# A change to a kernel

A Trainium2 kernel in raw Bass for eight cores. Each change is traced through the code before it is run; then its result is given, and at the end why.

## The inputs

From the reference program:

~~~python
kernel_name = 'mk_sandwich_d1_jaxref_2048_fb4429'
def setup_inputs(seed: int = 0):
    np.random.seed(seed)
    _w = jnp.asarray
    def _L0_attn_setup():
        import jax, jax.numpy as jnp
        import numpy as np
        DIM = 2048
        HEADS = 32
        WINDOW = 8
        B = 4
        N = 197
        def _local_mask(w, n):
            i = jnp.arange(n)[:, None]
            j = jnp.arange(n)[None, :]
            d = jnp.abs(i - j).astype(jnp.float32)
            in_win = (j >= i - w) & (j < i + w)
            return jnp.where(in_win, (w - d / 2.0) / w, 0.0)
        key = jax.random.key(seed)
        k1, k2, k3, k4 = jax.random.split(key, 4)
        x = jax.random.normal(k1, (B, N, DIM), dtype=jnp.float32)
        qkv_w = jax.random.normal(k2, (3 * DIM, DIM), dtype=jnp.float32) * 0.02
        proj_w = jax.random.normal(k3, (DIM, DIM), dtype=jnp.float32) * 0.02
        proj_b = jax.random.normal(k4, (DIM,), dtype=jnp.float32) * 0.02
        return {'x': x, 'qkv_w': qkv_w, 'proj_w': proj_w, 'proj_b': proj_b}
    _L0_attn_in = _L0_attn_setup()
    def _L0_ffn_setup():
        import jax, jax.numpy as jnp
        import numpy as np
        D_IN = 2048
        D_OUT = 2048
        EPS = 1e-05
        key = jax.random.key(seed)
        k_x, k_w = jax.random.split(key)
        x = jax.random.normal(k_x, (8, 2048, D_IN), dtype=jnp.float32)
        weight = jax.random.normal(k_w, (D_OUT, D_IN), dtype=jnp.float32)
        gamma = jnp.ones((D_OUT,), dtype=jnp.float32)
        beta = jnp.zeros((D_OUT,), dtype=jnp.float32)
        ln_weight = jnp.ones((D_IN,), dtype=jnp.float32)
        ln_bias = jnp.zeros((D_IN,), dtype=jnp.float32)
        return {'x': x, 'weight': weight, 'gamma': gamma, 'beta': beta, 'ln_weight': ln_weight, 'ln_bias': ln_bias}
    _L0_ffn_in = _L0_ffn_setup()
    _d = {
        "L0_attn_x": _L0_attn_in["x"],
        "L0_attn_qkv_w": _L0_attn_in["qkv_w"],
        "L0_attn_proj_w": _L0_attn_in["proj_w"],
        "L0_attn_proj_b": _L0_attn_in["proj_b"],
        "L0_ffn_weight": _L0_ffn_in["weight"],
        "L0_ffn_gamma": _L0_ffn_in["gamma"],
        "L0_ffn_beta": _L0_ffn_in["beta"],
        "L0_ffn_ln_weight": _L0_ffn_in["ln_weight"],
        "L0_ffn_ln_bias": _L0_ffn_in["ln_bias"],
    }
    _x0 = _d["L0_attn_x"]
    _d["L0_attn_x"] = jax.random.normal(jax.random.fold_in(jax.random.key(seed), 1), (1, 8192, 2048), dtype=_x0.dtype)
    del _x0
    return _d
~~~

## The kernel

This version passes the check below. Parts that the changes do not touch are left out, as marked.

~~~python
import numpy as np
import ml_dtypes
import concourse.bass as bass
import concourse.mybir as mybir
from concourse.bass_utils import run_bass_kernel_spmd
F32 = mybir.dt.float32
BF16 = mybir.dt.bfloat16
FP8 = mybir.dt.float8e4
U8 = mybir.dt.uint8
AF = mybir.ActivationFunctionType
ALU = mybir.AluOpType
AX = mybir.AxisListType
D = 2048
HD = 64
NCORES = 8
OWN = 1024
HALO = 8
NT = 8
TOK = OWN + 2 * HALO
# ... lines 20 to 22 left out
BAND = WRAP + 16
# ... lines 24 to 28 left out
NB = 512
HALFW = 8 * NB
FULLW = 16 * NB
VROW = 8 * 128
V_ITEMS = ([(0, vt) for vt in range(8)] + [(0, 8)] + [(1, vt) for vt in range(8)]
           + [(2, vt) for vt in range(8)] + [(2, 8)] + [(3, vt) for vt in range(8)])
STEPS = 64
ACT_APPLIES = (0, 5, 7)
LEAD = 1
FFN0 = 1 + NT - LEAD
# ... lines 39 to 44 stand in the diff
        self.sem = nc.alloc_semaphore(name)
        self.n = 0
    def on(self, inst):
        self.n += 1
        inst.then_inc(self.sem, 1)
        return self.n
def build_program():
    nc = bass.Bass("TRN2", target_bir_lowering=False)
    x_hbm = nc.dram_tensor("x_shard", [OWN + 2 * HALO, D], F32, kind="ExternalInput").ap()
    qk_strips = nc.dram_tensor("qk_strips", [32, 128, 16, 128], F32, kind="ExternalInput").ap()
    v_w = nc.dram_tensor("v_w", [4, 4, 128, 4 * NB], F32, kind="ExternalInput").ap()
    proj_wt = nc.dram_tensor("proj_wt", [4, 4, 128, 4 * NB], F32, kind="ExternalInput").ap()
# ... lines 57 to 65 left out
    def sem(name):
        return nc.alloc_semaphore(name)
    base = (nc.sbuf_base + 63) // 64 * 64
    at_small = base
    at_attn = at_small + 2624
# ... lines 71 to 74 left out
    at_f = at_v + 16 * VROW * 2
    size_f = 69760
    nc.alloc_sbuf_tensor("arena", [128, at_f + size_f - nc.sbuf_base], U8)
    def place(name, cols, dtype, at, rows=128):
        return nc.alloc_sbuf_tensor_at(name, [rows, cols], dtype, offset=at)
    ident = place("identb", 128, BF16, at_small)
    tst = place("tst", NT * 16, F32, at_small + 512)
    amaxc = place("amaxc", 32, F32, at_small + 1024)
    bnst = place("bnst", 9 * 24, F32, at_small + 1152)
    mv = place("mv", 9 * 4, F32, at_small + 2016)
    soft = place("soft", 48, F32, at_small + 2176)
    scalev = place("scalev", 1, F32, at_small + 2368)
    colmax = place("colmax", 1, F32, at_small + 2400)
    srow = place("srow", 1, F32, at_small + 2432, rows=1)
    epsv = place("epsv", 1, F32, at_small + 2464)
    eps2 = place("eps2", 1, F32, at_small + 2496)
# ... lines 91 to 98 stand in the diff
    xbuf4 = place("xbuf4", D, F32, at_f + 40960)
    xhalo = place("xhalo", D, F32, at_f + 51840, rows=2 * HALO)
    lnbf = place("lnbf", 2 * D, BF16, at_wp + 24576)
    lnT = place("lnT", 16 * TOK, BF16, at_lnT)
    VTOK = place("VTOK", 16 * VROW, BF16, at_v)
    Wf = place("Wf", 16 * VROW * 2, FP8, at_v)
    fwstage = place("fwstage", 2 * HS, F32, at_f)
    wbf = place("wbf", 4 * D, BF16, at_f + 8192)
# ... lines 107 to 109 left out
    VH = place("VH", D, BF16, at_f + 36352, rows=2 * HALO)
    wrapb = place("wrapb", NT * WRAP, BF16, at_f + 40448)
    KTz = place("KTz", 4 * TOK, BF16, at_f + 40960)
    vhal = place("vhal", NB, F32, at_f + 49280, rows=64)
# ... lines 114 to 120 left out
    junk = place("junk", D, BF16, at_f + 65536)
# ... lines 122 to 125 left out
    gam = place("gam", D, F32, at_wp)
    bet = place("bet", D, F32, at_wp + 8192)
# ... lines 128 to 130 left out
    xnT4 = attnT[:].rearrange("p (m c s) -> p m s c", c=128, s=4)
# ... lines 132 to 135 left out
    banks = [nc.alloc_psum_tensor(f"bank{i}", [128, NB], F32) for i in range(8)]
    vbanks = banks[0:4]
    tpx = [banks[4][:].bitcast(BF16), banks[5][:].bitcast(BF16)]
    qkbanks = banks[0:3]
    sbanks = banks[3:5]
    obanks = [banks[5], banks[6]]
    mbanks = [banks[7], banks[2], banks[0], banks[1], banks[3], banks[4], banks[5], banks[6]]
    ident_in_sem = sem("ident_in")
    consts = sem("consts")
    var_ready = sem("x_var_ready")
# ... lines 146 to 151 stand in the diff
    tx_v = sem("x_evacuated_v")
    tx_s = sem("x_evacuated_s")
    vq_in = [sem(f"v_w_quarter_in{i}") for i in range(4)]
    vw_in = [sem(f"v_w_in{ng}") for ng in range(1, 4)]
    tile_mm = sem("v_tile_mm")
    v_evv = sem("v_evacuated_v")
    v_evs = sem("v_evacuated_s")
    v_half = sem("v_halos_half_copied")
    d_clear = sem("d_cleared")
    vb_in = [sem(f"v_shifted_in{i}") for i in range(3)]
    def xs(u):
        slot = (u - 1) % 5
        if u == 0:
            return xhalo[:]
        return xbuf[:, slot * D:(slot + 1) * D] if slot < 3 else (xbuf3 if slot == 3 else xbuf4)[:]
    def x_rows(u):
        return 2 * HALO if u == 0 else 128
# ... lines 169 to 175 left out
    def x_evac(u, half):
        src = tpx[half].rearrange("p (k c) -> p k c", c=128)
        parts = [(0, 0, 8), (8, 8 + OWN, 8)] if u == 0 else [(0, 8 + 128 * (u - 1), 128)]
        return [(lnT3[:, half * 8:(half + 1) * 8, do:do + wd], src[:, :, so:so + wd]) for so, do, wd in parts]
    def v_evac(n):
        ng, vt = V_ITEMS[n]
# ... lines 182 to 199 left out
    centred = sem("centred")
# ... lines 201 to 241 left out
    def done_groups(G, half):
        return [n for n in range(5 * STEPS // 4) if step(G) and (16 * n + 15) // 10 == 2 * G + half]
# ... lines 244 to 246 left out
    def fw_strip(i):
        return ffn_wt[(i // 2) * 128:(i // 2 + 1) * 128, (i % 2) * HS:(i % 2 + 1) * HS]
    def fw_slot(i):
        return fwstage[:, (i % 2) * HS:(i % 2 + 1) * HS]
    def fw_sign(i):
        return Wf[:, (i // 2) * 2 * VROW + (i % 2) * HS:(i // 2) * 2 * VROW + (i % 2 + 1) * HS]
    lead = [("p", t_, ng) for t_, ng in ((0, 0), (0, 1), (1, 0), (1, 1), (2, 0), (2, 1), (0, 2), (1, 2), (2, 2), (0, 3))]
    rest = [("p", t_, ng) for t_ in range(LEAD, NT) for ng in range(4) if ("p", t_, ng) not in lead]
    ffn = [("f", t_, ng) for t_ in range(NT) for ng in range(4)]
    order = lead + rest + ffn
    gidx = {g: i for i, g in enumerate(order)}
    early = [(i, kc) for i in range(4) for kc in range(14)] + [(i, 14) for i in range(4)]
# ... lines 259 to 262 left out
    bank_mm = sem("t_bank_mm")
    evacd = sem("t_evacd")
# ... lines 265 to 283 left out
    y_in = [sem("t_y_in0"), sem("t_y_in1")]
    f_made = sem("t_f_made")
    last_made = sem("t_last_made")
    last_sq = sem("t_last_sq")
    last_y = sem("t_last_y")
    last_mean = sem("t_last_mean")
    last_centred = sem("t_last_centred")
    last_out = sem("t_last_out")
    f_sq = sem("t_f_sq")
    f_bias = sem("t_f_bias")
# ... lines 294 to 299 stand in the diff
    s_own = Count(nc, "s_own")
    def sc(t_, i, n=1):
        return tst[:, t_ * 16 + i:t_ * 16 + i + n]
    def at(t_):
        return abuf[:, (t_ % 3) * D:(t_ % 3 + 1) * D]
    def xb(t_):
        return xnb[:, (t_ % 2) * D:(t_ % 2 + 1) * D]
    def xt(t_):
# ... lines 308 to 312 left out
    def ft(t_):
        return fbuf[:, (t_ % 3) * D:(t_ % 3 + 1) * D]
    def yt(t_):
        return ybuf[:, (t_ % 2) * D:(t_ % 2 + 1) * D]
    def bank(i):
        return mbanks[i % NBANK][:]
    def block(ap, ng):
        return ap[:, ng * NB:(ng + 1) * NB]
# ... lines 321 to 323 left out
    def job(j):
        return 0 <= j < NT
    with nc.Block() as blk:
        @blk.sync
        def _(q):
            q.dma_start(out=xhalo[0:8, :], in_=x_hbm[0:8, :]).then_inc(x_in[0], 16)
            q.dma_start(out=xhalo[8:16, :], in_=x_hbm[OWN + HALO:OWN + 2 * HALO, :]).then_inc(x_in[0], 16)
# ... lines 331 to 341 left out
            def shift_v(ph):
                if ph >= 3:
                    q.wait_ge(o_mm, 2 * (ph - 2))
                done, to = vb_in[ph % 3], VB4[:, ph % 3]
                for a in range(4):
                    q.dma_start(out=to[32 * a + 16:32 * a + 32], in_=VTOK4[32 * a + 16:32 * a + 32, ph]).then_inc(done, 16)
                for a in range(3):
                    q.dma_start(out=to[32 * a:32 * a + 16], in_=VTOK4[32 * a + 32:32 * a + 48, ph]).then_inc(done, 16)
                q.dma_start(out=to[96:112, 0:7, :], in_=VTOK4[0:16, ph, 1:8, :]).then_inc(done, 16)
                q.dma_start(out=to[96:112, 7, :], in_=VH3[:, ph, :]).then_inc(done, 16)
# ... lines 352 to 364 left out
            def turn(j):
                q.wait_ge(xn_blk, j + 1)
                for a in range(2):
                    for b in range(4):
                        to, of = word_blocks(j, a, b)
                        q.dma_start(out=to, in_=of).then_inc(xn_low[j], 16)
            def load_y(t_):
                q.wait_ge(y_out, 16 * (t_ + 1))
                if t_ >= 2:
                    q.wait_ge(out_made, t_ - 1)
                q.dma_start(out=yt(t_), in_=y_hbm[128 * t_:128 * t_ + 128, :]).then_inc(y_in[t_ % 2], 16)
# ... lines 376 to 382 left out
            q.wait_ge(bank_mm, gidx[("p", NT - 1, 0)] + 1)
            q.dma_start(out=gam[:], in_=bias_bc[1]).then_inc(gb_in[0], 16)
            q.dma_start(out=bet[:], in_=bias_bc[2]).then_inc(gb_in[1], 16)
            turn(4)
            q.wait_ge(bank_mm, gidx[("p", NT - 1, 3)] + 1)
# ... lines 388 to 393 left out
            for t_ in range(3, NT):
                load_y(t_)
            for ng in range(4):
                q.wait_ge(out_made, NT + ng)
                q.dma_start(out=block(out_hbm[OWN - 128:OWN, :], ng), in_=block(ft(NT - 1), ng)).then_inc(last_out, 16)
            q.wait_ge(last_out, 64)
        @blk.gpsimd
        def _(g_):
# ... lines 402 to 408 stand in the diff
            def load_v(ng):
                g_.dma_start(out=vwbf[:, (ng % 2) * FULLW:(ng % 2 + 1) * FULLW].rearrange("p (q c) -> p q c", q=4),
                             in_=v_w[ng].rearrange("q p c -> p q c")).then_inc(vw_in[ng - 1], 16)
            def load_strip(n):
                if n >= 4:
                    g_.wait_ge(group_mm, 5 * (n // 2 - 1))
                g_.dma_start(out=wslot(n), in_=qk_strips[n // 2 + 16 * (n % 2)].rearrange("p k c -> p (k c)")
                             ).then_inc(qk_in[n % 4], 16)
            def load_proj(ng):
                g_.dma_start(out=Wp[:, ng * FULLW:(ng + 1) * FULLW].rearrange("p (q c) -> p q c", q=4),
                             in_=proj_wt[ng].rearrange("q p c -> p q c")).then_inc(wp_in[ng], 16)
            def wrap(H):
                g_.wait_ge(masked, H + 1)
                first = g_own.on(g_.tensor_add(ws4(H), ts4(H)[:, :, :, 0:WRAP], four(wrapb, H, WRAP)))
                g_.wait_ge(g_own.sem, first)
                g_.tensor_add(ws4(H)[:, :, :, 0:16], ws4(H)[:, :, :, 0:16], ts4(H)[:, :, :, WRAP:BAND]).then_inc(wrapped, 1)
# ... lines 425 to 437 left out
            g_.memset(Dm[:], 0.0).then_inc(d_clear, 1)
            g_.wait_ge(tile_mm, 9)
# ... lines 440 to 442 left out
            g_.wait_ge(tile_mm, 17)
# ... lines 444 to 448 left out
            g_.wait_ge(mask_in[1], 16)
            def centre(H):
                g_.wait_ge(maxed, H + 1)
                g_.tensor_add(ws3(H), ws3(H), each(neg_max(H))).then_inc(centred, 1)
            def norm(H):
                g_.wait_ge(recip, H + 1)
                if H >= 2:
                    g_.wait_ge(turned, H - 1)
                g_.tensor_mul(pns(H).rearrange("p (u c) -> p u c", c=WRAP), ws3(H), each(rtotal(H))).then_inc(normed, 1)
# ... lines 458 to 467 left out
            g_.wait_ge(group_mm, 75)
            g_.dma_start(out=lnw[:], in_=lnwb_bc[0]).then_inc(lnp_in[0], 16)
            g_.dma_start(out=lnb[:], in_=lnwb_bc[1]).then_inc(lnp_in[1], 16)
            wrap(PAIRS - 2)
            centre(PAIRS - 2)
            g_.wait_ge(group_mm, 5 * STEPS // 4)
# ... lines 474 to 477 left out
            g_.dma_start(out=xre[:], in_=x_hbm[HALO:HALO + 128, :]).then_inc(xre_in, 16)
            centre(PAIRS - 1)
            norm(PAIRS - 1)
            def xn_high_blocks(c):
                g_.wait_ge(xn_blk, c + 1)
                for a in range(2, 4):
                    for b in range(4):
                        to, of = word_blocks(c, a, b)
                        g_.dma_start(out=to, in_=of).then_inc(xn_high[c], 16)
            def store_y(j):
                g_.dma_start(out=y_hbm[128 * j:128 * j + 128, :], in_=at(j)).then_inc(y_out, 16)
            for s_ in range(1, SLOTS + 1):
                j, c = s_ - 1, s_ - 2
                if job(j - 1):
                    g_.wait_ge(xre_in, 16 * min(j + 1, NT))
                    if j >= 2:
                        g_.wait_ge(y_out, 16 * (j - 1))
                    store_y(j - 1)
                if s_ == 3:
                    g_.wait_ge(col_max, 1)
                    g_.tensor_reduce(srow[0:1, :], colmax[:], axis=AX.C, op=ALU.max).then_inc(all_max, 1)
                if job(c):
                    xn_high_blocks(c)
                if job(j):
                    g_.wait_ge(y_made, j + 1)
                    if j + 1 < NT:
                        g_.dma_start(out=xre[:], in_=x_hbm[HALO + 128 * (j + 1):HALO + 128 * (j + 2), :]
                                     ).then_inc(xre_in, 16)
                u = s_ - FFN0 - 1
                if 0 <= u < NT - 1:
                    g_.wait_ge(out_made, u + 1)
                    g_.dma_start(out=out_hbm[128 * u:128 * u + 128, :], in_=ft(u)).then_inc(out_done[u % 3], 16)
            for i in range(3):
                g_.wait_ge(out_done[i], 16 * len(range(i, NT - 1, 3)))
        @blk.tensor
        def _(t):
            def x_transposes(u):
                t.wait_ge(*x_applied(u))
                rows = x_rows(u)
                for half in range(2):
                    if u:
                        t.wait_ge(tx_v if half == 0 else tx_s, u)
                    for k8 in range(8):
                        kc = half * 8 + k8
                        last = t.transpose(tpx[half][:, k8 * 128:k8 * 128 + rows],
                                           ls(u)[0:rows, kc * 128:(kc + 1) * 128], ident[0:rows, 0:rows])
                    last.then_inc(half_tx, 1)
# ... lines 525 to 527 left out
            def v_part(n, i):
                v_tile(n, 4 * i, 4 * i + 4)
            def v_tile(n, k0, k1):
# ... lines 531 to 539 left out
                for kc in range(k0, k1):
                    last = t.matmul(vbanks[n % 4][:], lnT[:, kc * TOK + 128 * vt:kc * TOK + 128 * vt + 128],
                                    vwbf[:, (ng % 2) * FULLW + kc * NB:(ng % 2) * FULLW + (kc + 1) * NB],
                                    start=(kc == 0), stop=(kc == 15))
                if k1 == 16:
                    last.then_inc(tile_mm, 1)
            def v_halos(n):
# ... lines 547 to 551 left out
                for k8 in range(8):
                    for q in range(4):
                        kc = q // 2 * 8 + k8
                        last = t.matmul(vbanks[n % 4][32 * q:32 * q + 2 * HALO, :],
                                        lnT[:, kc * TOK + OWN:kc * TOK + OWN + 2 * HALO],
                                        vwbf[:, (q % 2) * FULLW + kc * NB:(q % 2) * FULLW + (kc + 1) * NB],
                                        start=(k8 == 0), stop=(k8 == 7))
                last.then_inc(tile_mm, 1)
            def qk(n0, n1):
                for n in range(n0, n1):
                    gg, kc = divmod(n, 16)
                    ph, gi = divmod(gg, 5)
                    is_k, c0, wd = groups[gi]
                    if kc == 0:
# ... lines 566 to 575 left out
                    last = t.matmul(qkbanks[gg % 3][:, 0:wd],
                                    wslot(2 * ph + is_k)[:, kc * 128:(kc + 1) * 128],
                                    lnT[:, kc * TOK + c0:kc * TOK + c0 + wd],
                                    start=(kc == 0), stop=(kc == 15))
                    if kc == 15:
                        last.then_inc(group_mm, 1)
            def scores_ready(H):
# ... lines 583 to 587 left out
                elif H == 0:
                    t.wait_ge(*v_evacuated(31))
            def scores(H):
                ph, b0 = H // 2, 4 * (H % 2)
                for i in range(4):
                    for a in range(4):
                        c0 = 128 * (b0 + i) + 32 * a
                        last = t.matmul(sbanks[H % 2][32 * a:32 * a + 32, 2 * BAND * i:2 * BAND * (i + 1)],
                                        qt(ph)[:, c0:c0 + 32], ktz(ph)[:, :, c0:c0 + BAND], start=True, stop=True)
                last.then_inc(score_mm, 1)
# ... lines 598 to 604 left out
            def values(H):
# ... lines 606 to 608 left out
                for i in range(4):
                    b = 4 * (H % 2) + i
                    for half, rows in ((0, VTOK4[:, ph, b, :]), (1, VB4[:, ph % 3, b, :])):
                        for h in range(2):
                            last = t.matmul(out[64 * h:64 * h + 64, i, :, 16 * half:16 * half + 16],
                                            rows[:, 64 * h:64 * h + 64],
                                            probs[:, :, 2 * i + h, 16 * half:16 * half + 16], start=True, stop=True)
                last.then_inc(o_mm, 1)
            def tail_mm(i, k0, k1):
                stage, t_, ng = order[i]
                for kc in range(k0, k1):
                    if i < 5 and kc in (0, 14, 15):
                        t.wait_ge(o_ev, 2 * max(kc + 1, 14))
                    if kc == 0:
                        if stage == "p" and t_ < 3:
                            t.wait_ge(wp_in[ng], 16)
                        if i >= NBANK:
                            t.wait_ge(evacd, i - NBANK + 1)
                        elif i == 1 or i == 3:
                            t.wait_ge(k_ev, 45 + k_through[i + 1])
                        elif i == 2:
                            t.wait_ge(q_ev, 32)
                        elif i == 7:
                            t.wait_ge(o_ev, PAIRS)
                        elif i == 4 or i == 5:
                            t.wait_ge(masked, PAIRS + i - 5)
                        elif i == 6:
                            t.wait_ge(o_ev, PAIRS - 1)
                    rhs = (Wp[:, (ng * 16 + kc) * NB:(ng * 16 + kc + 1) * NB] if stage == "p"
                           else Wf[:, kc * 2 * VROW + ng * NB:kc * 2 * VROW + (ng + 1) * NB])
                    lhs = attnT4[:, t_, kc, :] if stage == "p" else xnT4[:, 4 * t_ + kc // 4, kc % 4, :]
                    last = t.matmul(bank(i), lhs, rhs,
# ... lines 641 to 651 stand in the diff
            v_part(1, 1)
            v_part(2, 0)
            v_part(2, 1)
            x_transposes(4)
            v_part(0, 2)
            v_part(1, 2)
            v_part(2, 2)
            v_part(3, 0)
            v_part(3, 1)
            x_transposes(5)
            v_part(3, 2)
            v_part(0, 3)
            v_part(1, 3)
            v_part(2, 3)
            x_transposes(6)
            v_part(3, 3)
            v_tile(4, 0, 16)
            v_part(5, 0)
            v_part(5, 1)
            x_transposes(7)
            v_part(5, 2)
            v_part(5, 3)
            v_part(6, 0)
            x_transposes(8)
            v_part(6, 1)
            v_part(6, 2)
            v_part(7, 0)
            v_part(6, 3)
            v_part(7, 1)
            v_part(7, 2)
            v_part(7, 3)
# ... lines 683 to 710 left out
            def fill(n0, n1):
                for i, kc in early[n0:n1]:
                    tail_mm(i, kc, kc + 1)
# ... lines 714 to 729 left out
                tail_mm(i, 15, 16)
            for i in range(5, len(lead)):
                tail_mm(i, 0, 16)
            for s_ in range(1, SLOTS):
                stage, t_ = ("p", s_ - 1 + LEAD) if s_ < FFN0 else ("f", s_ - FFN0)
                if s_ == FFN0:
                    t.wait_ge(signed, 32)
                if stage == "f":
# ... lines 738 to 744 stand in the diff
            def x_copy(u):
                s.wait_ge(half_tx, 2 * u + 2)
                for dst, src in x_evac(u, 1):
                    last = s.copy(dst, src)
                last.then_inc(tx_s, 1)
            def v_copy(n):
                s.wait_ge(tile_mm, n + 1)
                if V_ITEMS[n][1] == 8:
                    if n > 8:
                        s.wait_ge(*v_evacuated(8))
                    for i in range(2):
                        s.copy(vhal[32 * i:32 * i + 2 * HALO, :],
                               vbanks[n % 4][64 + 32 * i:64 + 32 * i + 2 * HALO, :]).then_inc(v_half, 1)
# ... lines 758 to 760 left out
            def qk_copy(gg):
                ph, gi = divmod(gg, 5)
                is_k, c0, wd = groups[gi]
# ... lines 764 to 766 left out
                if is_k:
                    s.copy(ktz(ph)[0:64, 0, c0:c0 + wd], qkbanks[gg % 3][0:64, 0:wd])
                    s.copy(ktz(ph)[64:128, 1, c0:c0 + wd], qkbanks[gg % 3][64:128, 0:wd]).then_inc(k_ev, 1)
                else:
                    s.copy(qt(ph)[:, c0 - 8:c0 - 8 + wd], qkbanks[gg % 3][:, 0:wd]).then_inc(q_ev, 1)
# ... lines 772 to 776 left out
            def rstd(dst, src, n, ready, eps, scale=1.0):
                s.wait_ge(ready, n)
                s.wait_ge(s_own.sem, s_own.on(s.activation(dst, src, AF.Ln, bias=eps[:], scale=scale)))
# ... lines 780 to 782 left out
            def x_apply(u):
                rows = x_rows(u)
                s.wait_ge(var_ready, u + 1)
                s.wait_ge(s_own.sem, s_own.on(s.activation(mvc(u, 2)[0:rows], mvc(u, 1)[0:rows], AF.Ln,
                                                          bias=epsv[0:rows, :])))
                s.wait_ge(s_own.sem, s_own.on(s.activation(mvc(u, 2)[0:rows], mvc(u, 2)[0:rows], AF.Exp, scale=-0.5)))
                s.wait_ge(s_own.sem, s_own.on(s.activation(mvc(u, 3)[0:rows], mvc(u, 0)[0:rows], AF.Identity,
                                                          scale=mvc(u, 2)[0:rows])))
                if u >= 2:
                    s.wait_ge(half_tx, 2 * (u - 2) + 2)
                s.activation(ls(u)[0:rows, :], xs(u), AF.Identity, scale=mvc(u, 2)[0:rows],
                             bias=mvc(u, 3)[0:rows]).then_inc(applied_s, 1)
            s.wait_ge(consts, 3)
            s.activation(warm[:], warm[:], AF.Exp)
# ... lines 797 to 804 stand in the diff
            x_rstd(4)
            x_copy(4)
            x_apply(5)
            x_copy(5)
            x_rstd(6)
            v_copy(1)
            x_copy(6)
            v_copy(3)
            x_apply(7)
            x_rstd(8)
            x_copy(7)
            v_copy(5)
            x_copy(8)
# ... lines 818 to 822 left out
            def expo(H):
                s.wait_ge(centred, H + 1)
# ... lines 825 to 850 left out
            for n, strips in lead_strips.items():
                s.wait_ge(evacd, n + 1)
                for i in strips:
                    sign(i)
            for s_ in range(1, SLOTS + 1):
                todo = list(tail_strips(s_))
                j, u = s_ - 1, s_ - FFN0 - 1
                if job(j):
                    s.wait_ge(evacd, gidx[("p", j, 3)] + 1)
                    if j:
                        s.wait_ge(y_sq, j)
                    s.activation(junk[:], at(j), AF.Square, accum_out=sc(j, 4)).then_inc(a_sq, 1)
                if s_ == FFN0:
                    s.wait_ge(max_in, 16)
                    s.wait_ge(gb_in[0], 16)
                    s.activation(gam[:], gam[:], AF.Identity, scale=scalev[:]).then_inc(gam_scaled, 1)
                if 0 <= u < NT - 1:
                    s.wait_ge(f_made, u + 1)
                    if job(j):
                        s.wait_ge(a_sq, j + 1)
                    elif j == NT:
# ... lines 872 to 874 left out
                    s.activation(junk[:], ft(u), AF.Square, accum_out=sc(u, 14)).then_inc(f_sq, 1)
                if job(j):
# ... lines 877 to 879 left out
                if 0 <= u < NT - 1:
                    rstd(sc(u, 14), sc(u, 14), u + 1, f_var, epsv).then_inc(f_rstd, 1)
                    s.wait_ge(f_bias, u + 1)
                    s.activation(ft(u), ft(u), AF.Identity, bias=sc(u, 15), scale=sc(u, 14)).then_inc(f_normed, 1)
                if u == NT - 2:
                    s.wait_ge(f_sq, NT - 1)
                    for ng in range(4):
                        if ng == 3:
# ... lines 888 to 904 stand in the diff
                    s.wait_ge(y_made, j + 1)
                    s.wait_ge(a_sq, j + 1)
                    if job(u):
                        s.wait_ge(f_sq, u + 1)
                    s.activation(junk[:], at(j), AF.Square, accum_out=sc(j, 10)).then_inc(y_sq, 1)
                    rstd(sc(j, 12), sc(j, 12), j + 1, y_var, eps2, 1.0 + EPS).then_inc(y_rstd, 1)
        @blk.vector
        def _(v):
            def then(inst):
# ... lines 914 to 921 stand in the diff
                if u not in ACT_APPLIES:
                    v.bn_aggr(mvc(u, 0, 2)[0:rows], bnst[0:rows, 24 * u:24 * u + 24]).then_inc(var_ready, 1)
                    return
                then(v.bn_aggr(mvc(u, 0, 2)[0:rows], bnst[0:rows, 24 * u:24 * u + 24]))
                v.tensor_scalar(mvc(u, 0)[0:rows], mvc(u, 0)[0:rows], -1.0, None, ALU.mult).then_inc(var_ready, 1)
            def x_apply(u):
                if u >= 2:
                    v.wait_ge(half_tx, 2 * (u - 2) + 2)
                v.wait_ge(rstd_ready, len([i for i in range(u + 1) if i not in ACT_APPLIES]))
                v.tensor_scalar(ls(u), xs(u), mvc(u, 0), mvc(u, 2), ALU.subtract, ALU.mult).then_inc(applied_v, 1)
            def x_copy(u):
                v.wait_ge(half_tx, 2 * u + 1)
                for dst, src in x_evac(u, 0):
                    last = v.tensor_copy(dst, src)
                last.then_inc(tx_v, 1)
            def v_copy(n):
                ng, vt = V_ITEMS[n]
                v.wait_ge(tile_mm, n + 1)
                if vt == 8:
                    for i in range(2):
                        v.wait_ge(v_half, 2 * (n // 16) + i + 1)
                        rows = slice(32 * i, 32 * i + 2 * HALO)
                        last = v.tensor_add(VH[:, (ng + i) * NB:(ng + i + 1) * NB], vbanks[n % 4][rows, :], vhal[rows, :])
                    last.then_inc(v_evv, 1)
# ... lines 946 to 953 left out
                             four(maskm, H, BAND)).then_inc(masked, 1)
            def amax(i):
                v.wait_ge(fw_in[i % 2], 16 * (i // 2 + 1))
                v.reduce_max(amaxc[:, i:i + 1], fw_slot(i), axis=AX.X,
                             apply_absolute_value=True).then_inc(amaxed, 1)
            v.memset(epsv[:], EPS).then_inc(consts, 1)
            v.memset(eps2[:], EPS * EPS).then_inc(consts, 1)
            v.memset(warm[:], 0.0).then_inc(consts, 1)
# ... lines 962 to 972 stand in the diff
            x_copy(3)
            x_apply(4)
            x_stats(5)
            x_copy(4)
            x_stats(6)
            x_copy(5)
            x_apply(6)
# ... lines 980 to 982 left out
            x_copy(6)
            x_stats(8)
            v_copy(4)
            x_copy(7)
            x_apply(8)
            x_copy(8)
# ... lines 989 to 995 left out
            def top(H):
                v.wait_ge(wrapped, H + 1)
                v.reduce_max(neg_max(H), ws3(H), axis=AX.X, negate=True).then_inc(maxed, 1)
            def sums(H):
                v.wait_ge(exped, H + 1)
                then(v.reduce_sum(total(H), ws3(H), axis=AX.X))
                v.reciprocal(rtotal(H), total(H)).then_inc(recip, 1)
            def turn(H):
# ... lines 1004 to 1006 left out
                for a in range(4):
                    rows = slice(32 * a, 32 * a + 32)
                    last = v.transpose(dm(H)[rows, 256 * a:256 * a + 256], pns(H)[rows, :])
                last.then_inc(turned, 1)
# ... lines 1011 to 1031 left out
            def evac(t_, ng):
                i = gidx[("p", t_, ng)]
                v.wait_ge(bank_mm, i + 1)
                v.scalar_tensor_tensor(at(t_)[:, ng * NB:(ng + 1) * NB], bank(i), 1.0,
                                       projb[:, ng * NB:(ng + 1) * NB], ALU.mult, ALU.add,
                                       accum_out=sc(t_, ng)).then_inc(evacd, 1)
            def evac_ffn(t_, ng):
                i = gidx[("f", t_, ng)]
                if ng == 0 and t_ >= 3:
                    v.wait_ge(out_done[t_ % 3], 16 * (t_ // 3))
                v.wait_ge(bank_mm, i + 1)
                v.tensor_mul(ft(t_)[:, ng * NB:(ng + 1) * NB], bank(i),
                             gam[:, ng * NB:(ng + 1) * NB]).then_inc(evacd, 1)
            def stats_of(total_, squares, mean, var, sq_sem, n, var_sem):
                then(v.tensor_scalar(mean, total_, 1.0 / D, None, ALU.mult))
                then(v.tensor_mul(total_, mean, mean))
                v.wait_ge(sq_sem, n)
                v.tensor_scalar(var, squares, 1.0 / D, total_, ALU.mult, ALU.subtract).then_inc(var_sem, 1)
            v.wait_ge(projb_in, 16)
            for n, (stage, t_, ng) in enumerate(lead):
                evac(t_, ng)
                for i in lead_strips.get(n, ()):
                    amax(i)
            v.wait_ge(lnp_in[0], 16)
            v.wait_ge(lnp_in[1], 16)
            for s_ in range(1, SLOTS + 1):
                j, c, u, p = s_ - 1, s_ - 2, s_ - FFN0, s_ - FFN0 - 1
                def take(ng):
                    if s_ < FFN0:
                        if ng == 0 and s_ >= 3:
# ... lines 1062 to 1073 stand in the diff
                if job(c):
                    v.wait_ge(y_sq, c + 1)
                    then(v.scalar_tensor_tensor(ymid[:], at(c), sc(c, 11), lnw[:], ALU.subtract, ALU.mult))
                    v.wait_ge(y_rstd, c + 1)
                    v.scalar_tensor_tensor(xb(c), ymid[:], sc(c, 12), lnb[:], ALU.mult, ALU.add).then_inc(xn_made, 1)
                    if c == 0:
                        v.wait_ge(signed, 32)
                        v.wait_ge(amaxed, 32)
# ... lines 1082 to 1085 left out
                    v.transpose(xt(c).bitcast(F32).rearrange("p (k q s) -> p k s q", q=32, s=2),
                                xb(c).bitcast(F32).rearrange("p (k s q) -> p k s q", s=2, q=32)).then_inc(xn_blk, 1)
                if s_ == FFN0:
                    v.wait_ge(gam_scaled, 1)
                    v.wait_ge(gb_in[1], 16)
                if job(j):
                    v.wait_ge(evacd, gidx[("p", j, 3)] + 1)
                    then(v.reduce_sum(sc(j, 9), sc(j, 0, 4), axis=AX.X))
# ... lines 1094 to 1103 stand in the diff
                    v.wait_ge(v_own.sem, square)
                    then(v.tensor_scalar(fin[:, 10:11], fin[:, 14:15], 1.0 / D, EPS, ALU.mult, ALU.add))
                    v.scalar_tensor_tensor(fin[:, 12:13], fin[:, 9:10], -1.0 / (D * D), fin[:, 10:11],
# ... lines 1107 to 1121 stand in the diff
                if job(p):
                    v.wait_ge(f_made, p + 1)
                    stats_of(sc(p, 13), sc(p, 14), sc(p, 15), sc(p, 14), f_sq, p + 1, f_var)
                if job(j):
                    v.wait_ge(a_rstd, j + 1)
                    v.tensor_mul(sc(j, 8), sc(j, 5), sc(j, 7))
                    v.wait_ge(xre_in, 16 * (j + 1))
                    v.wait_ge(a_sq, j + 1)
                    v.scalar_tensor_tensor(at(j), at(j), sc(j, 7), xre[:], ALU.mult, ALU.add,
# ... lines 1131 to 1152 stand in the diff
                if 0 <= u < NT - 1:
# ... lines 1154 to 1160 stand in the diff
def column_blocks(w):
    return np.ascontiguousarray(w.T.reshape(4, 4, 128, 4, NB).transpose(3, 0, 2, 1, 4).reshape(4, 4, 128, 4 * NB))
def _host_prep(L0_attn_x, L0_attn_qkv_w, L0_attn_proj_w, L0_attn_proj_b,
               L0_ffn_weight, L0_ffn_gamma, L0_ffn_beta, L0_ffn_ln_weight,
               L0_ffn_ln_bias):
    bf = ml_dtypes.bfloat16
    x = np.ascontiguousarray(np.asarray(L0_attn_x, dtype=np.float32)[0])
    qkv_w = np.asarray(L0_attn_qkv_w, dtype=np.float32)
# ... lines 1169 to 1185 left out
    xp = np.zeros((SEQ + 2 * HALO, D), np.float32)
    xp[HALO:HALO + SEQ] = x
    x_shards = [np.ascontiguousarray(xp[c * OWN: c * OWN + OWN + 2 * HALO])
# ... lines 1189 to 1217 left out
def kernel(**inputs):
# ... lines 1219 to 1223 left out
    out = np.concatenate([np.asarray(res.results[c]["out"]) for c in range(NCORES)], axis=0)
    return out.reshape(1, SEQ, D).astype(np.float32)
~~~

## The check

Each version is built for the chip and then run in the instruction-level simulator with its race detector on. The run must end, and the outputs must be finite and agree with the reference within bounds. A version can fail by a data race, a semaphore race, a deadlock, NaN or inf, wrong values, a read of memory that it has not written, or a refusal by the build. The simulator fills memory that was never written with NaN and refuses most reads of bytes that still belong to an earlier tile.

## Change 1, to the kernel above

~~~diff
--- before.py
+++ after.py
@@ -39,6 +39,7 @@
 SLOTS = FFN0 + NT
 NBANK = 8
 HS = 1024
+HALFB = NB // 2
 ATT_STRIPS = 27
 class Count:
     def __init__(self, nc, name):
@@ -91,8 +92,8 @@
     attnT = place("attnT", 16 * OWN, BF16, at_attn)
     vwbf = place("vwbf", 2 * FULLW, BF16, at_attn)
     projb = place("projb", D, F32, at_lnp)
-    warm = place("warm", 1, F32, at_small + 2592)
-    fin = place("fin", 16, F32, at_small + 2528)
+    warm = place("warm", 1, F32, at_small + 256)
+    fin = place("fin", 20, F32, at_small + 2528)
     Wp = place("Wp", 4 * FULLW, BF16, at_wp)
     xbuf = place("xbuf", 3 * D, F32, at_wp)
     xbuf3 = place("xbuf3", D, F32, at_f)
@@ -146,6 +147,7 @@
     padded = sem("padded")
     x_in = [sem(f"x_in{u}") for u in range(9)]
     rstd_ready = sem("x_rstd_ready")
+    x_half_in = {u: sem(f"x_first_half_in{u}") for u in (1, NT)}
     applied_v = sem("x_applied_v")
     applied_s = sem("x_applied_s")
     half_tx = sem("x_half_transposed")
@@ -294,6 +296,7 @@
     f_normed = sem("t_f_normed")
     out_made = sem("t_out_made")
     gam_scaled = sem("t_gam_scaled")
+    last_half = sem("t_last_bank_half_mm")
     out_done = [sem(f"t_out_done{i}") for i in range(3)]
     v_own = Count(nc, "v_own")
     g_own = Count(nc, "g_own")
@@ -402,7 +405,12 @@
             def load_x(u):
                 if u >= 6:
                     g_.wait_ge(*x_applied(u - 5))
-                g_.dma_start(out=xs(u), in_=x_hbm[HALO + 128 * (u - 1):HALO + 128 * u, :]).then_inc(x_in[u], 16)
+                rows = x_hbm[HALO + 128 * (u - 1):HALO + 128 * u, :]
+                if u in x_half_in:
+                    g_.dma_start(out=xs(u)[:, 0:HS], in_=rows[:, 0:HS]).then_inc(x_half_in[u], 16)
+                    g_.dma_start(out=xs(u)[:, HS:D], in_=rows[:, HS:D]).then_inc(x_in[u], 16)
+                else:
+                    g_.dma_start(out=xs(u), in_=rows).then_inc(x_in[u], 16)
             def load_quarter(i):
                 c0 = i * 4 * NB
                 g_.dma_start(out=vwbf[:, c0:c0 + 4 * NB], in_=v_w[0, i]).then_inc(vq_in[i], 16)
@@ -641,11 +649,20 @@
                                     start=(kc == 0), stop=(kc == 15))
                 if k1 == 16:
                     last.then_inc(bank_mm, 1)
+            def last_group():
+                i, t_ = len(order) - 1, NT - 1
+                for half, done in ((0, last_half), (1, bank_mm)):
+                    t.wait_ge(evacd, i + half - NBANK + 1)
+                    for kc in range(16):
+                        c0 = kc * 2 * VROW + 3 * NB + HALFB * half
+                        last = t.matmul(bank(i + half)[:, 0:HALFB], xnT4[:, 4 * t_ + kc // 4, kc % 4, :],
+                                        Wf[:, c0:c0 + HALFB], start=(kc == 0), stop=(kc == 15))
+                    last.then_inc(done, 1)
             t.wait_ge(ident_in_sem, 16)
             x_transposes(0)
             x_transposes(1)
+            v_part(0, 0)
             x_transposes(2)
-            v_part(0, 0)
             x_transposes(3)
             v_part(1, 0)
             v_part(0, 1)
@@ -738,7 +755,9 @@
                     t.wait_ge(xn_low[t_], 128)
                     t.wait_ge(xn_high[t_], 128)
                 for ng in range(4):
-                    if gidx[(stage, t_, ng)] >= len(lead):
+                    if s_ == SLOTS - 1 and ng == 3:
+                        last_group()
+                    elif gidx[(stage, t_, ng)] >= len(lead):
                         tail_mm(gidx[(stage, t_, ng)], 0, 16)
         @blk.scalar
         def _(s):
@@ -797,8 +816,8 @@
             x_apply(0)
             x_copy(0)
             x_rstd(1)
+            x_copy(1)
             x_rstd(2)
-            x_copy(1)
             x_rstd(3)
             x_copy(2)
             x_copy(3)
@@ -888,17 +907,23 @@
                             s.wait_ge(y_in[(NT - 1) % 2], 16 * ((NT - 1) // 2 + 1))
                             s.activation(yt(NT - 1), yt(NT - 1), AF.Identity, bias=sc(NT - 1, 8), scale=-1.0
                                          ).then_inc(last_y, 1)
-                        s.wait_ge(last_made, ng + 1)
-                        s.activation(block(junk, ng), block(ft(NT - 1), ng), AF.Square,
-                                     accum_out=fin[:, 4 + ng:5 + ng]).then_inc(last_sq, 1)
+                        if ng < 3:
+                            s.wait_ge(last_made, ng + 1)
+                            s.activation(block(junk, ng), block(ft(NT - 1), ng), AF.Square,
+                                         accum_out=fin[:, ng:ng + 1]).then_inc(last_sq, 1)
+                    for half, to in ((0, 3), (1, 7)):
+                        cols = slice(3 * NB + HALFB * half, 3 * NB + HALFB * (half + 1))
+                        s.wait_ge(last_made, 4 + half)
+                        s.activation(junk[:, cols], ft(NT - 1)[:, cols], AF.Square,
+                                     accum_out=fin[:, to:to + 1]).then_inc(last_sq, 1)
                 if u == NT - 1:
-                    s.wait_ge(last_sq, 4)
+                    s.wait_ge(last_sq, 5)
                     s.wait_ge(f_var, NT)
                     s.wait_ge(s_own.sem, s_own.on(s.activation(fin[:, 11:12], fin[:, 7:8], AF.Ln, bias=fin[:, 12:13],
                                                               scale=1.0 / D)))
                     s.activation(fin[:, 11:12], fin[:, 11:12], AF.Exp, scale=-0.5).then_inc(f_rstd, 1)
                     s.wait_ge(last_mean, 1)
-                    for ng in (2, 3):
+                    for ng in (1, 2, 3):
                         s.activation(block(ft(u), ng), block(ft(u), ng), AF.Identity,
                                      bias=fin[:, 13:14]).then_inc(last_centred, 1)
                 if job(j):
@@ -914,8 +939,13 @@
                 v.wait_ge(v_own.sem, v_own.on(inst))
             def x_stats(u):
                 rows = x_rows(u)
-                v.wait_ge(x_in[u], 32 if u == 0 else 16)
+                if u in x_half_in:
+                    v.wait_ge(x_half_in[u], 16)
+                else:
+                    v.wait_ge(x_in[u], 32 if u == 0 else 16)
                 for c in range(4):
+                    if u in x_half_in and c == 2:
+                        v.wait_ge(x_in[u], 16)
                     done = v_own.on(v.bn_stats(bnst[0:rows, 24 * u + 6 * c:24 * u + 6 * c + 6],
                                                xs(u)[:, c * NB:(c + 1) * NB]))
                 v.wait_ge(v_own.sem, done)
@@ -962,11 +992,11 @@
             x_stats(0)
             x_stats(1)
             x_copy(0)
+            x_apply(1)
             x_stats(2)
-            x_apply(1)
+            x_copy(1)
             x_apply(2)
             x_stats(3)
-            x_copy(1)
             x_apply(3)
             x_copy(2)
             x_stats(4)
@@ -1062,12 +1092,20 @@
                             v.wait_ge(y_out, 16 * (s_ - 2))
                         if ("p", s_, ng) not in lead:
                             evac(s_, ng)
-                    elif s_ < SLOTS:
+                    elif s_ < SLOTS and not (u == NT - 1 and ng == 3):
                         evac_ffn(u, ng)
-                    if u == NT - 1:
+                    if u == NT - 1 and ng < 3:
                         v.wait_ge(evacd, gidx[("f", u, ng)] + 1)
                         v.scalar_tensor_tensor(block(ft(u), ng), block(ft(u), ng), 1.0, block(bet, ng), ALU.mult, ALU.add,
-                                               accum_out=fin[:, ng:ng + 1]).then_inc(last_made, 1)
+                                               accum_out=fin[:, 15 + ng:16 + ng]).then_inc(last_made, 1)
+                    elif u == NT - 1:
+                        for half, (done, n) in enumerate(((last_half, 1), (bank_mm, len(order)))):
+                            c0 = HALFB * half
+                            cols = slice(3 * NB + c0, 3 * NB + c0 + HALFB)
+                            v.wait_ge(done, n)
+                            then(v.tensor_mul(ft(u)[:, cols], bank(len(order) - 1 + half)[:, 0:HALFB], gam[:, cols]))
+                            v.scalar_tensor_tensor(ft(u)[:, cols], ft(u)[:, cols], 1.0, bet[:, cols], ALU.mult, ALU.add,
+                                                   accum_out=fin[:, 18 + half:19 + half]).then_inc(last_made, 1)
                 if s_ == 2:
                     v.wait_ge(amaxed, 32)
                     v.reduce_max(colmax[:], amaxc[:, 0:32], axis=AX.X).then_inc(col_max, 1)
@@ -1094,10 +1132,10 @@
                     stats_of(sc(j, 9), sc(j, 4), sc(j, 5), sc(j, 6), a_sq, j + 1, a_var)
                 take(0)
                 if p == NT - 1:
-                    v.wait_ge(last_made, 4)
-                    summed = v_own.on(v.reduce_sum(fin[:, 8:9], fin[:, 0:4], axis=AX.X))
-                    v.wait_ge(last_sq, 3)
-                    part = v_own.on(v.reduce_sum(fin[:, 14:15], fin[:, 4:7], axis=AX.X))
+                    v.wait_ge(last_made, 5)
+                    summed = v_own.on(v.reduce_sum(fin[:, 8:9], fin[:, 15:20], axis=AX.X))
+                    v.wait_ge(last_sq, 4)
+                    part = v_own.on(v.reduce_sum(fin[:, 14:15], fin[:, 0:4], axis=AX.X))
                     v.wait_ge(v_own.sem, summed)
                     square = v_own.on(v.tensor_mul(fin[:, 9:10], fin[:, 8:9], fin[:, 8:9]))
                     v.wait_ge(v_own.sem, part)
@@ -1107,15 +1145,13 @@
                                            ALU.mult, ALU.add).then_inc(f_var, 1)
                     v.tensor_scalar(fin[:, 13:14], fin[:, 8:9], -1.0 / D, None, ALU.mult).then_inc(last_mean, 1)
                     v.wait_ge(last_mean, 1)
-                    v.wait_ge(last_sq, 4)
-                    for ng in (0, 1):
-                        centred = v_own.on(v.tensor_scalar(block(ft(p), ng), block(ft(p), ng), fin[:, 13:14], None, ALU.add))
-                    v.wait_ge(v_own.sem, centred)
+                    v.wait_ge(last_sq, 5)
+                    then(v.tensor_scalar(block(ft(p), 0), block(ft(p), 0), fin[:, 13:14], None, ALU.add))
                     v.wait_ge(f_rstd, NT)
                     v.wait_ge(last_y, 1)
                     for ng in range(4):
-                        if ng >= 2:
-                            v.wait_ge(last_centred, ng - 1)
+                        if ng:
+                            v.wait_ge(last_centred, ng)
                         v.scalar_tensor_tensor(block(ft(p), ng), block(ft(p), ng), fin[:, 11:12], block(yt(p), ng),
                                                ALU.mult, ALU.subtract).then_inc(out_made, 1)
                     continue
@@ -1131,22 +1167,28 @@
                                            accum_out=sc(j, 9)).then_inc(y_made, 1)
                 for i in tail_strips(s_):
                     amax(i)
-                take(1)
-                if job(p):
+                def bias():
                     v.wait_ge(f_rstd, p + 1)
                     then(v.tensor_mul(sc(p, 15), sc(p, 15), sc(p, 14)))
                     v.tensor_scalar(sc(p, 15), sc(p, 15), sc(p, 8), -1.0, ALU.add, ALU.mult).then_inc(f_bias, 1)
+                def residual():
+                    v.wait_ge(y_in[p % 2], 16 * (p // 2 + 1))
+                    v.wait_ge(f_normed, p + 1)
+                    v.tensor_add(ft(p), ft(p), yt(p)).then_inc(out_made, 1)
+                if u == NT - 1:
+                    bias()
+                take(1)
+                if u == NT - 1:
+                    residual()
+                if job(p) and u < NT - 1:
+                    bias()
                 take(2)
                 if job(j):
                     if s_ < FFN0 - 1:
                         take(3)
                     v.wait_ge(y_made, j + 1)
                     stats_of(sc(j, 9), sc(j, 10), sc(j, 11), sc(j, 12), y_sq, j + 1, y_var)
-                def residual():
-                    v.wait_ge(y_in[p % 2], 16 * (p // 2 + 1))
-                    v.wait_ge(f_normed, p + 1)
-                    v.tensor_add(ft(p), ft(p), yt(p)).then_inc(out_made, 1)
-                if job(p) and u == NT - 1:
+                if job(p) and NT - 3 <= u < NT - 1:
                     residual()
                 if not (job(j) and s_ < FFN0 - 1):
                     take(3)
@@ -1154,7 +1196,7 @@
                     v.wait_ge(evacd, gidx[("f", u, 3)] + 1)
                     v.scalar_tensor_tensor(ft(u), ft(u), 1.0, bet[:], ALU.mult, ALU.add,
                                            accum_out=sc(u, 13)).then_inc(f_made, 1)
-                if job(p) and u < NT - 1:
+                if job(p) and u < NT - 3:
                     residual()
     return nc
 _NC_CACHE = {}
~~~

### Trace

1. Hunks in order.
- `HALFB` = 256.
- `warm` moves to at_small+256; `fin` grows from 16 to 20 columns.
- New semaphores `x_half_in` (u = 1 and 8) and `last_half`.
- `load_x` splits those two loads.
- New `last_group` on TensorE; `v_part(0, 0)` goes before `x_transposes(2)`; the last tail group goes through `last_group`.
- ScalarE: `x_copy(1)` before `x_rstd(2)`; the final squares are split; blocks 1 to 3 are centred there.
- VectorE: `x_stats` waits by halves; prologue order; `take` for the last block; final sums in new `fin` columns; `bias` and `residual` move.

2. Does `warm` or `fin` land on another tensor? `ident` is 128 bf16, so 256 bytes, at_small..+256. `warm` takes 256..260 and `tst` begins at 512. `fin` takes 2528..2608, and `at_attn = at_small + 2624`. The old `warm` at 2592 would have been hit, but it has moved. The arena does not grow. Some `place` lines are left out; the printed ones leave both spots free.

3. Can a half load be read early? `x_stats(1)` waits `x_half_in[1]` for 16, runs c = 0, 1 on columns 0..1023, then at c = 2 waits `x_in[1]` for 16 and reads 1024..2047. HS = 1024, so the cut agrees with the chunks. Both semaphores have one DMA each, and 16 is the full count, which the Trainium skill's DMA page asks for. Later readers of `xs(u)` come after `var_ready`, which follows both waits. u = 8 uses slot 7 % 5 = 2; `x_applied(3)` is waited once before both DMAs, and both are issued behind it. Closed.

4. Does the new prologue order deadlock? VectorE now runs stats 0, stats 1, copy 0, apply 1, stats 2, copy 1, apply 2, stats 3, apply 3, copy 2. ScalarE runs apply 0, copy 0, rstd 1, copy 1, rstd 2, rstd 3, copy 2.
- TensorE transposes(0) need only `ident_in_sem` and `x_applied(0)`, giving `half_tx` 2, so both copies of u = 0 pass.
- rstd 1 needs `var_ready` 2, from stats 1. Then apply 1 (`rstd_ready` 1) passes and transposes(1) gives `half_tx` 3 and 4, with `tx_v`, `tx_s` at 1.
- ScalarE copy 1 (`half_tx` 4) passes; VectorE copy 1 needs 3, after stats 2.
- rstd 2 needs `var_ready` 3, from stats 2, which VectorE runs before copy 1. Apply 2 needs `half_tx` 2 and `rstd_ready` 2.
- Apply 3 needs `half_tx` 4 and `rstd_ready` 3; neither needs transposes(2). Copy 2 needs `half_tx` 5.
No circle.

5. `v_part(0, 0)` reads lnT columns 0..127 for kc 0..3: halo columns 0..7 from u = 0, and u = 1's columns, both from half 0, hence `tx_v` at 2. Formerly `x_transposes(2)` stood before it with its own `tx_v` wait at 2. Does the part still wait? The waits of `v_tile` (lines 531 to 539) are left out. The printed order bears on this: `v_part(2, 0)` comes after `x_transposes(3)` and before `x_transposes(4)`, and reads u = 3's columns, which need `tx_v` at 4; `x_transposes(3)` waits only to 3. So the passing version needs waits inside `v_tile` that follow the tile. A wait for n = 0 is then likely, though unseen. Such a wait of `tx_v`/`tx_s` 2 is met by step 4's copies without transposes(2). The weight quarter is a GpSimd load; even queued behind `load_x(8)` it needs `x_applied(3)`, which step 4 shows to be free of this part. It writes banks[0], while the transposes use banks 4 and 5.

6. `last_group`: FFN0 = 8, SLOTS = 16, `len(order)` = 64, so i = 63.
- Half 0: waits `evacd` 56; bank(63) = mbanks[7] = banks[6], last used by group 55.
- Half 1: waits `evacd` 57; bank(64) = mbanks[0] = banks[7], last used by group 56 = ("f", 6, 0).
Evacuations run in order on VectorE, so these counts mean those groups. Each half has `start=(kc == 0)` in its own bank, so neither clears the other's bits. Columns are kc·2048 + 1536 + 256·half, 256 wide, ending at 2048: inside the row.
VectorE reads banks[6] after `last_half` 1 while TensorE writes banks[7]: different banks, no collision. `bank_mm` reaches 63 from groups 0..62 and 64 from half 1; VectorE waits 64.

7. Does anything still expect `evacd` 64? The last group no longer increments it. `take` waits `gidx[("f", u, ng)] + 1` only for ng < 3, at most 63. The `f_made` wait on block 3 is for u < 7. ScalarE's waits are on proj groups. No printed wait remains on 64.

8. The `take` branch at s_ = 15, u = 7, ng = 3: `tensor_mul` on `ft(7)` has one PSUM input and `gam`, and `then` orders it before the add with `bet`. The out_done wait for the slot was at ng = 0. Sums go to fin 18 and 19; `last_made` ends at 5. At s_ = 16, u = 8: both branches are skipped.

9. ScalarE at u = 6: squares go to fin 0, 1, 2, then 3 and 7, after `last_made` 1, 2, 3, 4, 5. The y negation stays inside `if ng == 3`, still reached since the loop is `range(4)`. `last_sq` ends at 5. VectorE sums 15:20 (all five written) after `last_made` 5, and 0:4 after `last_sq` 4; column 7 joins through `Ln` on `fin[:, 7:8]` after `last_sq` 5. The square sum is complete, and columns 8 to 14 overlap none of the new ones. `f_var` goes 7 to 8 = NT.

10. Centring: ScalarE does blocks 1, 2, 3 after `last_sq` 5 and `last_mean` 1, giving `last_centred` 1..3. VectorE does block 0 after `last_sq` 5, with `then`; its final loop waits `last_centred` ng. The blocks are disjoint until that wait. `f_rstd` NT covers fin 11.

11. Moved `bias` and `residual`. At s_ = 15, p = 6: `stats_of` (f_var 7), then `bias` waits `f_rstd` 7. ScalarE's rstd comes before its last-block code and needs only `f_sq` and `f_var`. `take(1)`, then `residual` waits `f_normed` 7, which ScalarE gives after `f_bias` 7 and before any `last_made` wait. No circle.
At s_ = 13 and 14 (u = 5, 6) `bias` precedes `take(2)` and `residual` precedes `take(3)`; `f_made` p+1 came from the slot before. For s_ = 9..12 it stays at the end. Each p gets exactly one residual: p = 0..3, 4..5, 6.
`load_y(7)` waits `out_made` 6, from residual 5 at s_ = 14, so slot 1 of ybuf is free. The final out_made counts 8..11 match `NT + ng`. `bias` and `residual` are defined after the `continue`, before use, in each trip.

12. Weighing: every printed count, bank and column agrees. The riskiest new access is TensorE writing bank(64) beside VectorE's read of bank(63); `t.wait_ge(evacd, i + half - NBANK + 1)` closes its reuse, and the banks differ. The remaining doubt is the unseen wait in `v_tile` for `v_part(0, 0)`, which step 5 makes likely. The forecast is a pass.

Verdict before the run: it passes the check (chance of passing: 88 in 100).

### Result

The version passed the check.

## Why change 1 passed

A near version failed with a data race:

~~~text
PsumBankConflict: PSUM bank conflict (core 0): DVE READ(bank6) and the earlier PE WRITE(bank6) both use PSUM bank 6, partitions 0-31, and nothing orders them: the earlier instruction is PE instruction #4064 and engine DVE is only synchronized with PE instructions through #4048.
Prior Instruction I-5569 :  PE Matmult out=[dt.float32@bank6_set+256:[[512, 128], [1, 256]]] in=[dt.float8e4@Wf_67_set+32512:[[32768, 128], [1, 256]], dt.bfloat16@attnT_54_set+15875:[[16384, 128], [4, 128]]] start_tensor_calc=False stop_tensor_calc=True tile_size=(128, 128) tile_position=(0, 0)  update:S[t_bank_mm]++1
[cut]
~~~

From that version to this one:

~~~diff
--- before.py
+++ after.py
@@ -652,9 +652,9 @@
             def last_group():
                 i, t_ = len(order) - 1, NT - 1
-                t.wait_ge(evacd, i - NBANK + 1)
                 for half, done in ((0, last_half), (1, bank_mm)):
+                    t.wait_ge(evacd, i + half - NBANK + 1)
                     for kc in range(16):
                         c0 = kc * 2 * VROW + 3 * NB + HALFB * half
-                        last = t.matmul(bank(i)[:, HALFB * half:HALFB * (half + 1)], xnT4[:, 4 * t_ + kc // 4, kc % 4, :],
+                        last = t.matmul(bank(i + half)[:, 0:HALFB], xnT4[:, 4 * t_ + kc // 4, kc % 4, :],
                                         Wf[:, c0:c0 + HALFB], start=(kc == 0), stop=(kc == 15))
                     last.then_inc(done, 1)
@@ -1104,5 +1104,5 @@
                             cols = slice(3 * NB + c0, 3 * NB + c0 + HALFB)
                             v.wait_ge(done, n)
-                            then(v.tensor_mul(ft(u)[:, cols], bank(len(order) - 1)[:, c0:c0 + HALFB], gam[:, cols]))
+                            then(v.tensor_mul(ft(u)[:, cols], bank(len(order) - 1 + half)[:, 0:HALFB], gam[:, cols]))
                             v.scalar_tensor_tensor(ft(u)[:, cols], ft(u)[:, cols], 1.0, bet[:, cols], ALU.mult, ALU.add,
                                                    accum_out=fin[:, 18 + half:19 + half]).then_inc(last_made, 1)
~~~

The likeliest break was the split last group: VectorE reads half 0 while TensorE still writes half 1. `mbanks[7]` is `banks[6]` and `mbanks[0]` is `banks[7]`, so with i = 63 `bank(i + half)[:, 0:HALFB]` puts the halves in two banks. VectorE reads the same two through `bank(len(order) - 1 + half)[:, 0:HALFB]`. The second bank's reuse is guarded by `t.wait_ge(evacd, i + half - NBANK + 1)`: 57, the evacuation of ("f", 6, 0), index 56.

The near version kept both halves in `bank(i)`, at column offset `HALFB * half`. Its message names PE #4064, writing `bank6_set+256` with the `t_bank_mm` update: the last matmul of half 1. The DVE read is ordered only through #4048. Half 1 is sixteen matmuls and the near version has no wait between the halves, so #4048 is half 0's last matmul, which signals `last_half`. The columns are disjoint, yet it is refused. The deciding rule is in the message and on the PSUM page: two engines conflict by bank and quadrant, not by address.

The rest holds by the printed counts: `last_made` 5, `last_sq` 5, no printed wait on `evacd` above 63, and `out_made` 7 from the residuals, then 8 to 11.

The trace in hindsight. Step 6 decided it: it placed the halves in `banks[6]` and `banks[7]` and recounted the `evacd` waits as 56 and 57. Step 5 rested on left-out lines of `v_tile`, inferring the wait for `v_part(0, 0)` from where `v_part(2, 0)` stands; step 2 also leaned on unseen `place` lines. The pass settles both doubts for the checker. No run on a chip is shown.

To carry over. When a matmul group is split so that another engine drains one part while TensorE writes the next, check that the parts lie in different PSUM banks (or quadrants) and that each added bank waits for its own last reader.
